# Pre-LayerNorm relational GNN layer with edge-type messages and residual segment sum

A Trainium2 kernel in raw Bass, and a series of changes to it. Each change is traced through the code, then its result is given.

The kernel normalises 98 node tiles of 128 rows: the vector engine computes the statistics, the scalar engine applies scale, shift and Relu, and the tensor engine transposes each tile and multiplies it by all four edge-type weights. The biased results go to a DRAM table, from which gpsimd gathers one row per edge into three rotating `messages` slots, using indices that the scalar engine stages in `row_stage`. For each superblock of eight edge tiles (195 full ones and a last one of three), the vector engine builds one-hot matrices for every node tile in the superblock's range and the tensor engine sums the messages into alternating halves of `ps_sum`. One pass later `add_sums` adds the finished half to `acc`, which holds the residual `x`. Counting semaphores order everything, several of them with starting increments that stand for buffers free at the outset.

## The reference

~~~python
import numpy as np
import jax
import jax.numpy as jnp
def _softmax(x, axis=-1):
    return jax.nn.softmax(x, axis=axis)
def _gelu(x):
    return jax.nn.gelu(x, approximate=True)
def _silu(x):
    return jax.nn.silu(x)
def _sigmoid(x):
    return jax.nn.sigmoid(x)
def _layernorm(x, axis=-1, eps=1e-05):
    m = jnp.mean(x, axis=axis, keepdims=True)
    v = jnp.var(x, axis=axis, keepdims=True)
    return (x - m) / jnp.sqrt(v + eps)
def _scatter_add(tgt, idx, src, axis=0):
    return tgt.at[idx].add(src)
def _segment_sum(src, seg, n):
    return jax.ops.segment_sum(src, seg, n)
kernel_name = 'mk_gnn_preln_d1_gnn_r8_4a04e2'
def setup_inputs(seed: int=0):
    np.random.seed(seed)
    _w = jnp.asarray
    def _rec_inputs():
        import jax
        import jax.numpy as jnp
        _gk = jax.random.key(seed)
        x = -0.0003713 + 1 * jax.random.normal(jax.random.fold_in(_gk, 1), (12500, 128), jnp.float32)
        src = jax.random.randint(jax.random.fold_in(_gk, 2), (200000,), 0, 12500, jnp.int32)
        dst = jnp.minimum((12500 * jax.random.uniform(jax.random.fold_in(_gk, 3), (200000,)) ** 2.0).astype(jnp.int32), 99999)
        _o = jnp.argsort(dst, stable=True)
        src = src[_o]
        dst = dst[_o]
        edge_type_4 = jax.random.randint(jax.random.fold_in(_gk, 12), (200000,), 0, 4, jnp.int32)
        return (x, src, dst, edge_type_4)
    x, src, dst, edge_type_4 = _rec_inputs()
    def _L0_gnn_setup():
        import jax, jax.numpy as jnp
        import numpy as np
        N_NODES = 12500
        N_EDGES = 75000
        IN_FEATS = 128
        OUT_FEATS = 128
        N_ETYPES = 4
        key = jax.random.key(seed)
        k_x, k_ei, k_et, k_w, k_b = jax.random.split(key, 5)
        x = jax.random.normal(k_x, (N_NODES, IN_FEATS), dtype=jnp.float32)
        edge_index = jax.random.randint(k_ei, (2, N_EDGES), 0, N_NODES, dtype=jnp.int64)
        edge_types = jax.random.randint(k_et, (N_EDGES,), 0, N_ETYPES, dtype=jnp.int64)
        W = jax.random.normal(k_w, (N_ETYPES, IN_FEATS, OUT_FEATS), dtype=jnp.float32) * (1.0 / np.sqrt(IN_FEATS))
        b = jax.random.normal(k_b, (N_ETYPES, OUT_FEATS), dtype=jnp.float32) * 0.01
        return {'x': x, 'edge_index': edge_index, 'edge_types': edge_types, 'W': W, 'b': b}
    _L0_gnn_all = _L0_gnn_setup()
    _L0_gnn_in = {k: v for k, v in _L0_gnn_all.items() if k in ('W', 'b')}
    del _L0_gnn_all
    return {'x': x, 'src': src, 'dst': dst, 'edge_type_4': edge_type_4, 'L0_gnn_W': _L0_gnn_in['W'], 'L0_gnn_b': _L0_gnn_in['b']}
def reference(x, src, dst, edge_type_4, L0_gnn_W, L0_gnn_b):
    import jax
    import jax.numpy as jnp
    def _L0_gnn_ref(x, edge_index, edge_types, W, b):
        import jax, jax.numpy as jnp
        import numpy as np
        N_NODES = 12500
        N_EDGES = 75000
        IN_FEATS = 128
        OUT_FEATS = 128
        N_ETYPES = 4
        N = x.shape[0]
        src, dst = (edge_index[0], edge_index[1])
        xs = x[src]
        msgs = jnp.zeros((xs.shape[0], W.shape[2]), dtype=x.dtype)
        for i in range(W.shape[0]):
            mask = (edge_types == i)[:, None]
            msgs = msgs + jnp.where(mask, xs @ W[i] + b[i], 0.0)
        out = jax.ops.segment_sum(msgs, dst, num_segments=N)
        return out
    edge_index = jnp.stack([src, dst])
    h = jnp.maximum(_layernorm(x, axis=-1), 0.0)
    x = x + _L0_gnn_ref(h, edge_index, edge_type_4, L0_gnn_W, L0_gnn_b)
    return x
_drawn_inputs = setup_inputs
def setup_inputs(seed=0):
    import zlib
    import numpy as np
    out = dict(_drawn_inputs(seed))
    spreads = {}
    factors = {'L0_gnn_b': 2.754}
    for name, (base, spread) in spreads.items():
        noise = np.random.default_rng([zlib.crc32(name.encode()), seed]).standard_normal(out[name].shape)
        drawn = base * np.exp(spread * noise) if base else spread * noise
        out[name] = jnp.asarray(drawn.astype(out[name].dtype))
    for name, factor in factors.items():
        out[name] = (out[name] * factor).astype(out[name].dtype)
    return out
~~~

## The kernel

This version passes the check below.

~~~python
import concourse.bass as bass
import numpy as np
from concourse import mybir
F32 = mybir.dt.float32
I32 = mybir.dt.int32
ALU = mybir.AluOpType
ACT = mybir.ActivationFunctionType
AX = mybir.AxisListType
P = 128
EPS = 1e-5
SB_TILES = 8
SLOTS = 3
GROUP = 14
def gnn_program(nc, x, src, dst, etype, w, b, out, table):
    n_nodes, d = x.shape
    n_edges = src.shape[0]
    n_types = w.shape[0]
    assert d == P
    node_tiles = -(-n_nodes // P)
    full_node_tiles = n_nodes // P
    node_tail = n_nodes - full_node_tiles * P
    edge_tiles = -(-n_edges // P)
    full_edge_tiles = n_edges // P
    edge_tail = n_edges - full_edge_tiles * P
    chunks = -(-edge_tiles // P)
    full_chunks = full_edge_tiles // P
    tail_rows = full_edge_tiles - full_chunks * P
    sb_per_chunk = P // SB_TILES
    full_sbs = edge_tiles // SB_TILES
    last_tiles = edge_tiles - full_sbs * SB_TILES
    assert full_sbs % SLOTS == 0 and last_tiles and edge_tail and node_tail
    assert node_tiles % GROUP == 0 and GROUP % 2 == 0
    groups = node_tiles // GROUP
    ydim = n_types * d
    pad_dst = node_tiles * P - 1
    assert pad_dst >= n_nodes
    def sb(name, shape, dt=F32):
        return nc.alloc_sbuf_tensor(name, shape, dt)
    def ps(name, shape):
        return nc.alloc_psum_tensor(name, shape, F32)
    def sem(name):
        return nc.alloc_semaphore(name)
    acc = sb("acc", [P, node_tiles, d])
    table_row = sb("table_row", [P, chunks, P], I32)
    dst_col = sb("dst_col", [P, chunks, P])
    ident = sb("ident", [P, P])
    node_iota = sb("node_iota", [P, P])
    tile_base = sb("tile_base", [P, node_tiles])
    src_rows = sb("src_rows", [P, chunks, P], I32)
    type_rows = sb("type_rows", [P, chunks, P], I32)
    dst_rows = sb("dst_rows", [P, chunks, P], I32)
    row_f = sb("row_f", [P, chunks, P])
    dst_f = sb("dst_f", [P, chunks, P])
    lohi = sb("lohi", [P, 2, chunks])
    lohi_sb = sb("lohi_sb", [chunks, 2, sb_per_chunk], I32)
    ranges_by_chunk = sb("ranges_by_chunk", [chunks, sb_per_chunk, 4], I32)
    ranges = sb("ranges", [1, chunks, sb_per_chunk * 4], I32)
    w_sb = sb("w_sb", [d, n_types, d])
    bias = sb("bias", [P, ydim])
    stats = sb("stats", [P, GROUP, 6])
    mean_var = sb("mean_var", [P, groups, GROUP, 2])
    std = sb("std", [P, groups, GROUP])
    rstd = sb("rstd", [P, groups, GROUP])
    shift = sb("shift", [P, groups, GROUP])
    eps = sb("eps", [P, 1])
    h = sb("h", [P, 2, d])
    h_t = sb("h_t", [P, 2, P])
    y = sb("y", [P, 2, 2, ydim])
    row_stage = sb("row_stage", [P, SLOTS, SB_TILES], I32)
    messages = sb("messages", [P, SLOTS, SB_TILES, d])
    onehot = sb("onehot", [P, SB_TILES, P])
    ps_t = ps("ps_t", [P, 2, 512])
    ps_y = ps("ps_y", [P, 2, 512])
    ps_sum = ps("ps_sum", [P, 2, 512])
    loaded_dst = sem("loaded_dst")
    loaded_src = sem("loaded_src")
    loaded_w = sem("loaded_w")
    loaded_x = [sem(f"loaded_x{g}") for g in range(groups)]
    consts = sem("consts")
    chain = sem("chain")
    pads_set = sem("pads_set")
    acc_pad_set = sem("acc_pad_set")
    rows_f_ready = sem("rows_f_ready")
    transposed = sem("transposed")
    untransposed = sem("untransposed")
    ranges_made = sem("ranges_made")
    ranges_ready = sem("ranges_ready")
    stats_ready = sem("stats_ready")
    std_ready = sem("std_ready")
    norm_ready = sem("norm_ready")
    h_ready = sem("h_ready")
    h_transposed = sem("h_transposed")
    h_t_ready = sem("h_t_ready")
    y_done = sem("y_done")
    y_ready = sem("y_ready")
    y_stored = [sem(f"y_stored{k}") for k in range(2)]
    stage_ready = sem("stage_ready")
    slot_free = [sem(f"slot_free{k}") for k in range(SLOTS)]
    gathered = [sem(f"gathered{k}") for k in range(SLOTS)]
    onehot_ready = sem("onehot_ready")
    half_free = sem("half_free")
    pair_added = sem("pair_added")
    slots_taken = sem("slots_taken")
    stored = sem("stored")
    flat_ranges = ranges[:, :, :].rearrange("p c s -> p (c s)")
    flat_rows = table_row[:, :, :].rearrange("p c t -> p (c t)")
    flat_dst = dst_col[:, :, :].rearrange("p c t -> p (c t)")
    flat_acc = acc[:, :, :].rearrange("p n f -> p (n f)")
    chunk_edges = P * P
    n_transposes = 2 * chunks + 2
    def halves(tiles):
        return (0, -(-tiles // 2)), (-(-tiles // 2), tiles)
    def load_range(eng, s):
        regs = [eng.alloc_register(f"{eng.engine.name}_{n}_{nc.next_id()}") for n in ("lo", "hi")]
        eng.reg_load(regs, flat_ranges[0:1, bass.ds(s * 4, 2)])
        return (eng.snap(regs[0], min_val=0, max_val=node_tiles - 1),
                eng.snap(regs[1], min_val=1, max_val=node_tiles), regs)
    with nc.Block() as block:
        @block.sync
        def _(sp):
            for n, (rows, dram, signal) in enumerate(((dst_rows, dst, loaded_dst), (src_rows, src, loaded_src),
                                                      (type_rows, etype, loaded_src))):
                sp.dma_start(rows[:, 0:full_chunks, :],
                             dram[0:full_chunks * chunk_edges].rearrange("(c r e) -> r c e", r=P, e=P)).then_inc(signal, 16)
                at = full_chunks * chunk_edges
                sp.wait_ge(pads_set, n + 1)
                sp.dma_start(rows[0:tail_rows, full_chunks, :],
                             dram[at:at + tail_rows * P].rearrange("(r e) -> r e", e=P)).then_inc(signal, 16)
                at += tail_rows * P
                sp.dma_start(rows[tail_rows:tail_rows + 1, full_chunks, 0:edge_tail],
                             dram[at:at + edge_tail].rearrange("(r e) -> r e", r=1)).then_inc(signal, 16)
            sp.wait_ge(ranges_made, 1)
            sp.dma_start(ranges[:, :, :], ranges_by_chunk[:, :, :].rearrange("c s k -> c (s k)")).then_inc(ranges_ready, 16)
            with sp.Fori(0, node_tiles // 4) as i:
                for k in range(2):
                    sp.wait_ge(y_ready, i * 4 + (2 * (k + 1) + 2))
                    at = i * 4 + 2 * k
                    sp.dma_start(table[bass.ds(at * P, 2 * P), :].rearrange("(n p) f -> p n f", p=P),
                                 y[:, k, :, :]).then_inc(y_stored[k], 16)
            for k in range(node_tiles % 4 // 2):
                at = node_tiles - 2
                sp.wait_ge(y_ready, node_tiles + 2)
                sp.dma_start(table[at * P:node_tiles * P, :].rearrange("(n p) f -> p n f", p=P),
                             y[:, k, :, :]).then_inc(y_stored[k], 16)
            sp.wait_ge(stored, 1)
            half = full_node_tiles // 2
            for a, z in ((0, half), (half, full_node_tiles)):
                sp.dma_start(out[a * P:z * P, :].rearrange("(n p) f -> p n f", p=P), acc[:, a:z, :]).then_inc(stored, 16)
            sp.dma_start(out[full_node_tiles * P:n_nodes, :], acc[0:node_tail, full_node_tiles, :]).then_inc(stored, 16)
            sp.wait_ge(stored, 1 + 3 * 16)
        @block.gpsimd
        def _(pool):
            pool.iota(node_iota[:, :], pattern=[[1, P]], base=0, channel_multiplier=0,
                      allow_small_or_imprecise_dtypes=True).then_inc(consts, 1)
            pool.iota(tile_base[:, :], pattern=[[P, node_tiles]], base=0, channel_multiplier=0,
                      allow_small_or_imprecise_dtypes=True).then_inc(consts, 1)
            pool.memset(ident[:, :], 0.0).then_inc(consts, 1)
            pool.wait_ge(consts, 3)
            pool.affine_select(out=ident[:, :], in_=ident[:, :], compare_op=ALU.not_equal, fill=1.0,
                               base=0, pattern=[[-1, P]], channel_multiplier=1).then_inc(consts, 1)
            pool.wait_ge(y_stored[0], 16 * (node_tiles // 4 + node_tiles % 4 // 2))
            pool.wait_ge(y_stored[1], 16 * (node_tiles // 4))
            def gather(k, tiles):
                for t in range(tiles):
                    pool.indirect_dma_start(
                        messages[:, k, t, :], None, table.rearrange("n (t f) -> (n t) f", f=d),
                        bass.IndirectOffsetOnAxis(ap=row_stage[:, k, t:t + 1], axis=0)).then_inc(gathered[k], 16)
            with pool.Fori(0, full_sbs // SLOTS) as i:
                for k in range(SLOTS):
                    pool.wait_ge(stage_ready, i * SLOTS + (k + 1))
                    pool.wait_ge(slot_free[k], i + 1)
                    pool.sem_inc(slots_taken, 1)
                    gather(k, SB_TILES)
            pool.wait_ge(stage_ready, full_sbs + 1)
            pool.wait_ge(slot_free[0], full_sbs // SLOTS + 1)
            gather(0, last_tiles)
        @block.scalar
        def _(act):
            act.dma_start(w_sb[:, :, :], w.rearrange("t i o -> i t o")).then_inc(loaded_w, 16)
            act.dma_start(bias[:, :], b.rearrange("(a t) o -> a (t o)", a=1).broadcast_to([P, ydim])).then_inc(loaded_w, 16)
            for g in range(groups):
                n = GROUP if g < groups - 1 else GROUP - 1
                act.dma_start(acc[:, g * GROUP:g * GROUP + n, :],
                              x[g * GROUP * P:(g * GROUP + n) * P, :].rearrange("(n p) f -> p n f", p=P)
                              ).then_inc(loaded_x[g], 16)
            act.wait_ge(acc_pad_set, 1)
            act.dma_start(acc[0:node_tail, full_node_tiles, :], x[full_node_tiles * P:n_nodes, :]).then_inc(loaded_x[-1], 16)
            with act.Fori(0, groups) as g:
                act.wait_ge(stats_ready, g + 1)
                nc.scalar.activation(std[:, bass.ds(g, 1), :], mean_var[:, bass.ds(g, 1), :, 1], ACT.Sqrt,
                                     bias=eps[:, 0:1]).then_inc(std_ready, 1)
                act.wait_ge(norm_ready, g + 1)
                with act.Fori(0, GROUP // 2) as i:
                    for k in range(2):
                        n = g * GROUP + i * 2 + k
                        act.wait_ge(h_transposed, n)
                        nc.scalar.activation(h[:, k, :], flat_acc[:, bass.ds(n * d, d)], ACT.Relu,
                                             bias=shift[:, bass.ds(g, 1), bass.ds(i * 2 + k, 1)],
                                             scale=rstd[:, bass.ds(g, 1), bass.ds(i * 2 + k, 1)]).then_inc(h_ready, 1)
                        act.wait_ge(h_transposed, n + 1)
                        act.wait_ge(y_done, n)
                        nc.scalar.copy(h_t[:, k, :], ps_t[:, k, 0:P]).then_inc(h_t_ready, 1)
            with act.Fori(0, full_sbs // SLOTS) as i:
                for k in range(SLOTS):
                    act.wait_ge(gathered[k], i * (16 * SB_TILES))
                    nc.scalar.copy(row_stage[:, k, :],
                                   flat_rows[:, bass.ds((i * SLOTS + k) * SB_TILES, SB_TILES)]).then_inc(stage_ready, 1)
            act.wait_ge(gathered[0], full_sbs // SLOTS * 16 * SB_TILES)
            nc.scalar.copy(row_stage[:, 0, 0:last_tiles],
                           flat_rows[:, full_sbs * SB_TILES:edge_tiles]).then_inc(stage_ready, 1)
        @block.vector
        def _(dve):
            links = [0]
            def link(ins):
                links[0] += 1
                ins.then_inc(chain, 1)
                dve.wait_ge(chain, links[0])
            nc.vector.memset(dst_rows[:, full_chunks, :], pad_dst).then_inc(pads_set, 1)
            nc.vector.memset(src_rows[:, full_chunks, :], 0).then_inc(pads_set, 1)
            nc.vector.memset(type_rows[:, full_chunks, :], 0).then_inc(pads_set, 1)
            nc.vector.memset(acc[:, full_node_tiles, :], 0.0).then_inc(acc_pad_set, 1)
            nc.vector.memset(ranges_by_chunk[:, :, :], 0)
            link(nc.vector.memset(eps[:, :], EPS))
            dve.wait_ge(loaded_dst, 3 * 16)
            nc.vector.tensor_copy(dst_f[:, :, :], dst_rows[:, :, :]).then_inc(rows_f_ready, 1)
            nc.vector.tensor_reduce(lohi[:, 0, :], dst_rows[:, :, :], AX.X, ALU.min).then_inc(rows_f_ready, 1)
            nc.vector.tensor_reduce(lohi[:, 1, :], dst_rows[:, :, :], AX.X, ALU.max).then_inc(rows_f_ready, 1)
            dve.wait_ge(loaded_src, 6 * 16)
            nc.vector.scalar_tensor_tensor(out=row_f[:, :, :], in0=src_rows[:, :, :], scalar=float(n_types),
                                           in1=type_rows[:, :, :], op0=ALU.mult, op1=ALU.add).then_inc(rows_f_ready, 1)
            for m, (op, out_) in enumerate(((ALU.min, lohi_sb[:, 0, :]), (ALU.max, lohi_sb[:, 1, :]))):
                dve.wait_ge(transposed, m + 1)
                ins = nc.vector.tensor_reduce(out_, ps_t[0:chunks, m, 0:P].rearrange("c (s t) -> c s t", t=SB_TILES),
                                              AX.X, op)
                ins.then_inc(untransposed, 1)
            dve.wait_ge(untransposed, 2)
            link(nc.vector.tensor_scalar(lohi_sb[:, :, :], lohi_sb[:, :, :], P.bit_length() - 1, None,
                                         ALU.arith_shift_right))
            nc.vector.tensor_copy(ranges_by_chunk[:, :, 0], lohi_sb[:, 0, :])
            nc.vector.tensor_scalar_add(ranges_by_chunk[:, :, 1], lohi_sb[:, 1, :], 1.0).then_inc(ranges_made, 1)
            for c in range(chunks):
                dve.wait_ge(transposed, 3 + 2 * c)
                nc.vector.tensor_copy(table_row[:, c, :], ps_t[:, 0, 0:P]).then_inc(untransposed, 1)
                dve.wait_ge(transposed, 4 + 2 * c)
                nc.vector.tensor_copy(dst_col[:, c, :], ps_t[:, 1, 0:P]).then_inc(untransposed, 1)
            dve.sem_inc(y_ready, 2)
            dve.wait_ge(loaded_w, 32)
            for g in range(groups):
                dve.wait_ge(loaded_x[g], 16 if g < groups - 1 else 32)
                for n in range(GROUP):
                    nc.vector.bn_stats(stats[:, n, :], acc[:, g * GROUP + n, :]).then_inc(chain, 1)
                links[0] += GROUP
                dve.wait_ge(chain, links[0])
                for n in range(GROUP):
                    ins = nc.vector.bn_aggr(mean_var[:, g, n, :], stats[:, n, :])
                    ins.then_inc(chain, 1)
                links[0] += GROUP
                dve.wait_ge(chain, links[0])
                dve.sem_inc(stats_ready, 1)
                dve.wait_ge(std_ready, g + 1)
                link(nc.vector.reciprocal(rstd[:, g, :], std[:, g, :]))
                nc.vector.scalar_tensor_tensor(out=shift[:, g, :], in0=mean_var[:, g, :, 0], scalar=-1.0,
                                               in1=rstd[:, g, :], op0=ALU.mult, op1=ALU.mult).then_inc(norm_ready, 1)
                for n in range(g * GROUP, (g + 1) * GROUP):
                    k = n // 2 % 2
                    dve.wait_ge(y_done, n + 2)
                    if n % 2 == 0 and n >= 4:
                        dve.wait_ge(y_stored[k], 16 * (n // 4))
                    nc.vector.tensor_tensor(y[:, k, n % 2, :], ps_y[:, n % 2, 0:ydim], bias[:, :],
                                            ALU.add).then_inc(y_ready, 1)
            q_reg = dve.alloc_register("dve_pair")
            before_reg = dve.alloc_register("dve_tile_before")
            dve.reg_mov(q_reg, 0)
            dve.reg_mov(before_reg, 0)
            dve.wait_ge(consts, 4)
            dve.wait_ge(ranges_ready, 16)
            link(nc.vector.memset(ps_sum[:, 1, 0:d], 0.0))
            def add_sums(parity, tile):
                dst_ap = flat_acc[:, bass.ds(tile * d, d)]
                return nc.vector.tensor_tensor(dst_ap, dst_ap, ps_sum[:, bass.ds(parity, 1), 0:d], ALU.add)
            def superblock(s, tiles):
                lo, hi, regs = load_range(dve, s)
                with dve.Fori(lo, hi) as j:
                    q = dve.snap(q_reg, min_val=0, max_val=1 << 20)
                    before = dve.snap(before_reg, min_val=0, max_val=node_tiles - 1)
                    for half, (a, z) in enumerate(halves(tiles)):
                        dve.wait_ge(half_free, q * 2 + (half + 1))
                        nc.vector.scalar_tensor_tensor(
                            out=onehot[:, a:z, :],
                            in0=node_iota[:, :].unsqueeze(1).broadcast_to([P, z - a, P]),
                            scalar=tile_base[:, bass.ds(j, 1)],
                            in1=flat_dst[:, bass.ds(s * SB_TILES + a, z - a)].unsqueeze(2).broadcast_to([P, z - a, P]),
                            op0=ALU.add, op1=ALU.is_equal).then_inc(onehot_ready, 1)
                    dve.wait_ge(pair_added, q)
                    dve.wait_ge(half_free, q * 2 + 2)
                    add_sums((q + 1) % 2, before).then_inc(pair_added, 1)
                    dve.reg_mov(before_reg, j)
                    dve.reg_add(q_reg, q_reg, 1)
                for r in regs:
                    dve.free_register(r)
            with dve.Fori(0, full_sbs) as s:
                superblock(s, SB_TILES)
            superblock(full_sbs, last_tiles)
            q = dve.snap(q_reg, min_val=0, max_val=1 << 20)
            dve.wait_ge(pair_added, q)
            dve.wait_ge(half_free, q * 2 + 2)
            add_sums((q + 1) % 2, dve.snap(before_reg, min_val=0, max_val=node_tiles - 1)).then_inc(stored, 1)
        @block.tensor
        def _(pe):
            pe.wait_ge(consts, 4)
            pe.wait_ge(rows_f_ready, 3)
            for m in range(2):
                nc.tensor.transpose(ps_t[0:chunks, m, 0:P], lohi[:, m, :], ident[:, :]).then_inc(transposed, 1)
            pe.wait_ge(rows_f_ready, 4)
            for c in range(chunks):
                for m, rows in enumerate((row_f, dst_f)):
                    pe.wait_ge(untransposed, 2 * c + m + 1)
                    nc.tensor.transpose(ps_t[:, m, 0:P], rows[:, c, :], ident[:, :]).then_inc(transposed, 1)
            pe.wait_ge(untransposed, n_transposes)
            pe.wait_ge(loaded_w, 32)
            def project(n, k):
                pe.wait_ge(h_t_ready, n + 1)
                pe.wait_ge(y_ready, n + 1)
                nc.tensor.matmul(ps_y[:, k, 0:ydim], h_t[:, k, :], w_sb[:, :, :].rearrange("i t o -> i (t o)"),
                                 start=True, stop=True).then_inc(y_done, 1)
            def transpose_h(n, k):
                pe.wait_ge(h_ready, n + 1)
                nc.tensor.transpose(ps_t[:, k, 0:P], h[:, k, :], ident[:, :]).then_inc(h_transposed, 1)
            pe.sem_inc(y_done, 1)
            with pe.Fori(0, node_tiles // 2) as i:
                for k in range(2):
                    n = i * 2 + k
                    transpose_h(n, k)
                    project(n, k)
            q_reg = pe.alloc_register("pe_pair")
            pe.reg_mov(q_reg, 0)
            pe.wait_ge(ranges_ready, 16)
            for k in range(SLOTS):
                pe.sem_inc(slot_free[k], 1)
            pe.sem_inc(half_free, 2)
            def superblock(s, k, tiles, needed):
                lo, hi, regs = load_range(pe, s)
                with pe.Fori(lo, hi):
                    q = pe.snap(q_reg, min_val=0, max_val=1 << 20)
                    parity = q % 2
                    pe.wait_ge(gathered[k], needed)
                    pe.wait_ge(pair_added, q)
                    for half, (a, z) in enumerate(halves(tiles)):
                        pe.wait_ge(onehot_ready, q * 2 + (half + 1))
                        for t in range(a, z):
                            ins = nc.tensor.matmul(ps_sum[:, bass.ds(parity, 1), 0:d], onehot[:, t, :],
                                                   messages[:, k, t, :], start=(t == 0), stop=(t == tiles - 1))
                        ins.then_inc(half_free, 1)
                    pe.reg_add(q_reg, q_reg, 1)
                pe.wait_ge(half_free, pe.snap(q_reg, min_val=0, max_val=1 << 20) * 2 + 2)
                pe.sem_inc(slot_free[k], 1)
                for r in regs:
                    pe.free_register(r)
            with pe.Fori(0, full_sbs // SLOTS) as i:
                for k in range(SLOTS):
                    superblock(i * SLOTS + k, k, SB_TILES, i * (16 * SB_TILES) + 16 * SB_TILES)
            superblock(full_sbs, 0, last_tiles, full_sbs // SLOTS * 16 * SB_TILES + 16 * last_tiles)
_INS = ["x", "src", "dst", "edge_type_4", "L0_gnn_W", "L0_gnn_b"]
def kernel(**inputs):
    import concourse.bacc as _bacc
    from concourse.bass_utils import run_bass_kernel_spmd as _run
    nc = _bacc.Bacc("TRN2", target_bir_lowering=False, num_devices=1)
    arrays, args = {}, []
    for name in _INS:
        a = np.ascontiguousarray(inputs[name])
        arrays[f"in_{name}"] = a
        args.append(nc.dram_tensor(f"in_{name}", a.shape, mybir.dt.from_np(a.dtype), kind="ExternalInput").ap())
    n_nodes, d = inputs["x"].shape
    n_types = inputs["L0_gnn_W"].shape[0]
    args.append(nc.dram_tensor("out", (n_nodes, d), F32, kind="ExternalOutput").ap())
    rows = -(-n_nodes // P) * P
    args.append(nc.dram_tensor("message_table", (rows, n_types * d), F32).ap())
    gnn_program(nc, *args)
    r = _run(nc, [arrays], core_ids=[0])
    return r.results[0]["out"]
~~~

## The check

Each version is built for the chip and then run in the instruction-level simulator with its race detector on. The run must end, and the outputs must be finite and agree with the reference within bounds. A version can fail by a data race (a PSUM bank conflict among them), a semaphore race, a deadlock, NaN or inf, wrong values, a read of memory that it has not written, or a refusal by the build. The simulator fills memory that was never written with NaN and refuses most reads of bytes that still belong to an earlier tile.

## Change 1, to the kernel above

~~~diff
--- before.py
+++ after.py
@@ -172,7 +172,6 @@
                     pool.sem_inc(slots_taken, 1)
                     gather(k, SB_TILES)
             pool.wait_ge(stage_ready, full_sbs + 1)
-            pool.wait_ge(slot_free[0], full_sbs // SLOTS + 1)
             gather(0, last_tiles)
         @block.scalar
         def _(act):
@@ -193,19 +192,19 @@
                 with act.Fori(0, GROUP // 2) as i:
                     for k in range(2):
                         n = g * GROUP + i * 2 + k
-                        act.wait_ge(h_transposed, n)
+                        act.wait_ge(h_transposed, n + 1)
                         nc.scalar.activation(h[:, k, :], flat_acc[:, bass.ds(n * d, d)], ACT.Relu,
                                              bias=shift[:, bass.ds(g, 1), bass.ds(i * 2 + k, 1)],
                                              scale=rstd[:, bass.ds(g, 1), bass.ds(i * 2 + k, 1)]).then_inc(h_ready, 1)
-                        act.wait_ge(h_transposed, n + 1)
-                        act.wait_ge(y_done, n)
+                        act.wait_ge(h_transposed, n + 2)
+                        act.wait_ge(y_done, n + 1)
                         nc.scalar.copy(h_t[:, k, :], ps_t[:, k, 0:P]).then_inc(h_t_ready, 1)
             with act.Fori(0, full_sbs // SLOTS) as i:
                 for k in range(SLOTS):
-                    act.wait_ge(gathered[k], i * (16 * SB_TILES))
+                    act.wait_ge(slot_free[k], i + 1)
                     nc.scalar.copy(row_stage[:, k, :],
                                    flat_rows[:, bass.ds((i * SLOTS + k) * SB_TILES, SB_TILES)]).then_inc(stage_ready, 1)
-            act.wait_ge(gathered[0], full_sbs // SLOTS * 16 * SB_TILES)
+            act.wait_ge(slot_free[0], full_sbs // SLOTS + 1)
             nc.scalar.copy(row_stage[:, 0, 0:last_tiles],
                            flat_rows[:, full_sbs * SB_TILES:edge_tiles]).then_inc(stage_ready, 1)
         @block.vector
@@ -263,7 +262,7 @@
                                                in1=rstd[:, g, :], op0=ALU.mult, op1=ALU.mult).then_inc(norm_ready, 1)
                 for n in range(g * GROUP, (g + 1) * GROUP):
                     k = n // 2 % 2
-                    dve.wait_ge(y_done, n + 2)
+                    dve.wait_ge(y_done, n + 3)
                     if n % 2 == 0 and n >= 4:
                         dve.wait_ge(y_stored[k], 16 * (n // 4))
                     nc.vector.tensor_tensor(y[:, k, n % 2, :], ps_y[:, n % 2, 0:ydim], bias[:, :],
@@ -274,7 +273,7 @@
             dve.reg_mov(before_reg, 0)
             dve.wait_ge(consts, 4)
             dve.wait_ge(ranges_ready, 16)
-            link(nc.vector.memset(ps_sum[:, 1, 0:d], 0.0))
+            nc.vector.memset(ps_sum[:, 1, 0:d], 0.0).then_inc(pair_added, 1)
             def add_sums(parity, tile):
                 dst_ap = flat_acc[:, bass.ds(tile * d, d)]
                 return nc.vector.tensor_tensor(dst_ap, dst_ap, ps_sum[:, bass.ds(parity, 1), 0:d], ALU.add)
@@ -291,7 +290,7 @@
                             scalar=tile_base[:, bass.ds(j, 1)],
                             in1=flat_dst[:, bass.ds(s * SB_TILES + a, z - a)].unsqueeze(2).broadcast_to([P, z - a, P]),
                             op0=ALU.add, op1=ALU.is_equal).then_inc(onehot_ready, 1)
-                    dve.wait_ge(pair_added, q)
+                    dve.wait_ge(pair_added, q + 1)
                     dve.wait_ge(half_free, q * 2 + 2)
                     add_sums((q + 1) % 2, before).then_inc(pair_added, 1)
                     dve.reg_mov(before_reg, j)
@@ -302,7 +301,7 @@
                 superblock(s, SB_TILES)
             superblock(full_sbs, last_tiles)
             q = dve.snap(q_reg, min_val=0, max_val=1 << 20)
-            dve.wait_ge(pair_added, q)
+            dve.wait_ge(pair_added, q + 1)
             dve.wait_ge(half_free, q * 2 + 2)
             add_sums((q + 1) % 2, dve.snap(before_reg, min_val=0, max_val=node_tiles - 1)).then_inc(stored, 1)
         @block.tensor
@@ -326,7 +325,8 @@
             def transpose_h(n, k):
                 pe.wait_ge(h_ready, n + 1)
                 nc.tensor.transpose(ps_t[:, k, 0:P], h[:, k, :], ident[:, :]).then_inc(h_transposed, 1)
-            pe.sem_inc(y_done, 1)
+            pe.sem_inc(h_transposed, 1)
+            pe.sem_inc(y_done, 2)
             with pe.Fori(0, node_tiles // 2) as i:
                 for k in range(2):
                     n = i * 2 + k
@@ -344,7 +344,7 @@
                     q = pe.snap(q_reg, min_val=0, max_val=1 << 20)
                     parity = q % 2
                     pe.wait_ge(gathered[k], needed)
-                    pe.wait_ge(pair_added, q)
+                    pe.wait_ge(pair_added, q + 1)
                     for half, (a, z) in enumerate(halves(tiles)):
                         pe.wait_ge(onehot_ready, q * 2 + (half + 1))
                         for t in range(a, z):
~~~

The change adds starting increments to `h_transposed`, `y_done` and `pair_added`, raises waits on them by one, makes the scalar engine wait on `slot_free` instead of `gathered`, and drops the last `slot_free[0]` wait on gpsimd. Two things are to be checked: whether every raised wait still counts the same finished instruction, and whether `slot_free[k]` implies that the gathers have finished reading `row_stage`.

`h_transposed` now starts at 1, `y_done` at 2 instead of 1, and the `ps_sum` memset gives `pair_added` its first count. The activation's `n + 1` therefore means n transposes, the copy's `n + 2` means n + 1 transposes, and its `y_done` of `n + 1` means n - 1 projections. The vector engine's `n + 3` means n + 1 projections. `pair_added` at `q + 1` means the memset and the adds of passes 0 to q - 1, so pass 0 still waits for the memset. Every raised wait names the same finished instruction. The starting increments of `h_transposed` and `y_done` precede the projection loop and need no activation, and the memset precedes the first superblock.

`slot_free[k]` is 1 plus one per finished superblock on slot `k`. A superblock makes at least one pass, because `hi` is the maximum tile plus one, and each pass waits on `gathered[k]`. After round i - 1 that count is i * 128, eight gathers of 16, so `slot_free[k]` at `i + 1` implies that `row_stage` has been read. `stage_ready` at 196 stands behind `slot_free[0]` at 66, the dropped wait's count.

Verdict: it passes the check.

Result: the version passed the check.

## Change 2, to the kernel above

~~~diff
--- before.py
+++ after.py
@@ -274,7 +274,7 @@
             dve.reg_mov(before_reg, 0)
             dve.wait_ge(consts, 4)
             dve.wait_ge(ranges_ready, 16)
-            link(nc.vector.memset(ps_sum[:, 1, 0:d], 0.0))
+            nc.vector.memset(ps_sum[:, 1, 0:d], 0.0).then_inc(pair_added, 1)
             def add_sums(parity, tile):
                 dst_ap = flat_acc[:, bass.ds(tile * d, d)]
                 return nc.vector.tensor_tensor(dst_ap, dst_ap, ps_sum[:, bass.ds(parity, 1), 0:d], ALU.add)
~~~

The change makes the `ps_sum` memset increment `pair_added` in place of its `link` on `chain`, and leaves every wait on `pair_added` as it was. Two things are to be checked: whether the tensor engine's `pair_added` wait keeps its matmuls off a `ps_sum` half that `add_sums` still reads, and whether the wait before `add_sums` covers the previous `add_sums` write to `acc`.

The memset now supplies the first count of `pair_added`. Matmul pair q writes half `q % 2`, which the `add_sums` of pass q - 1 reads. `pe.wait_ge(pair_added, q)` is met by the memset and passes 0 to q - 2, so it no longer covers that read. The matmuls also wait for `onehot_ready` at `q * 2 + (half + 1)`, and that one-hot is queued behind the add in the strict-FIFO vector queue, so this place is still ordered.

Before `add_sums` the vector engine waits for `pair_added` at `q`. In pass 0 that is 0, true at once, and `half_free` at 2 is met by the starting increment. `add_sums` then reads half (0 + 1) % 2 = 1, which the memset wrote, and no wait covers the memset. Two one-hot builds stand between them, and the Trainium skill's VectorE page found one intervening instruction enough in the cases it measured, but the detector asks for a wait.

From pass 1 the wait also misses the previous add to `acc`. Pass 0 comes first, so the race is on `ps_sum`.

Verdict: it fails with a data race.

Result: the version failed with a data race.

~~~text
RaceCondition: Single-core race (core 0)
READ(ps_sum) without proper synchronization with prior op WRITE(ps_sum) which is DVE instruction #350, but this READ is only synchronized with DVE instructions through #347.
Prior Instruction I-934 : DVE Memset wait:S[ranges_ready]>=16 out=[dt.float32@ps_sum_set+512:[[1024, 128], [1, 128]]] mode=Const constant=0  update:S[pair_added]++1
Current Instruction I-990 : DVE TensorTensor out=[dt.float32@acc_set:R[DVE_tmp_995][[12544, 128], [1, 128]]] in=[dt.float32@acc_set:R[DVE_tmp_995][[12544, 128], [1, 128]], dt.float32@ps_sum_set:R[DVE_tmp_1005][[1024, 128], [1, 128]]] op=AluOpType.add  update:S[pair_added]++1
~~~

## Change 3, on top of change 1

~~~diff
--- before.py
+++ after.py
@@ -168,7 +168,6 @@
             with pool.Fori(0, full_sbs // SLOTS) as i:
                 for k in range(SLOTS):
                     pool.wait_ge(stage_ready, i * SLOTS + (k + 1))
-                    pool.wait_ge(slot_free[k], i + 1)
                     pool.sem_inc(slots_taken, 1)
                     gather(k, SB_TILES)
             pool.wait_ge(stage_ready, full_sbs + 1)
~~~

The change removes the `slot_free[k]` wait from the gpsimd gather loop, leaving the `stage_ready` wait ahead of each `gather`. Two things are to be checked: whether `stage_ready` at that count implies that the matmuls have finished reading `messages` slot `k`, and whether `row_stage` slot `k` stays unchanged until the gathers that read it have completed.

`stage_ready` is incremented only by the scalar engine's copies into `row_stage`, one per superblock in order. The count `i * SLOTS + (k + 1)` is therefore the copy of round i for slot `k`. That copy stands behind `act.wait_ge(slot_free[k], i + 1)`. The tensor engine raises `slot_free[k]` once at the start and once per superblock on that slot, after `half_free` has reached `q * 2 + 2`. `half_free` starts at 2 and gains two per pass from the last matmul of each half, so that value means all matmuls of the superblock are done. The matmuls that read `messages` slot `k` in round i - 1 have finished before gpsimd issues the next gather.

The next copy into `row_stage[:, k, :]` waits for `slot_free[k]` at i + 2. That needs the superblock of round i, which makes at least one pass and waits for `gathered[k]` at i * 128 + 128. No other gathers on the slot have been issued, so this is the full count of all eight, 16 each. The indices stay unchanged until the gathers using them complete.

Verdict: it passes the check.

Result: the version passed the check.

## Change 4, to the kernel above

~~~diff
--- before.py
+++ after.py
@@ -340,10 +340,10 @@
             pe.sem_inc(half_free, 2)
             def superblock(s, k, tiles, needed):
                 lo, hi, regs = load_range(pe, s)
+                pe.wait_ge(gathered[k], needed)
                 with pe.Fori(lo, hi):
                     q = pe.snap(q_reg, min_val=0, max_val=1 << 20)
                     parity = q % 2
-                    pe.wait_ge(gathered[k], needed)
                     pe.wait_ge(pair_added, q)
                     for half, (a, z) in enumerate(halves(tiles)):
                         pe.wait_ge(onehot_ready, q * 2 + (half + 1))
~~~

The change moves the tensor engine's `gathered[k]` wait in `superblock` from inside the node-tile loop to just before it. Two things are to be checked: whether one wait for `needed` orders the gathers before the `messages` reads of every pass of the loop, and whether no later gather can write slot `k` until `slot_free[k]` is raised after the last pass.

`gathered[k]` only grows, and `needed` does not depend on the pass: for round i it is `i * (16 * SB_TILES) + 16 * SB_TILES`, or i * 128 + 128. Eight gathers at 16 each raise it from i * 128 to exactly that, so the value means all eight have landed. The Trainium skill's DMA page says that only the full increment shows this. The wait stands ahead of `with pe.Fori(lo, hi)` on the engine that issues the matmuls, so every `messages` read in every pass comes behind it. For the last superblock `needed` is 65 * 128 + 48 = 8368, which three more gathers supply.

The next gather into slot `k` stands behind `pool.wait_ge(slot_free[k], i + 1)` for its own round, or `slot_free[0]` at 66 for the last one. `pe.sem_inc(slot_free[k], 1)` comes after the loop and after `half_free` at `q * 2 + 2`, which counts two matmul halves for every pass. The slot is not rewritten between passes. Only the loop's entry and the register reads of `q` and `parity` stood between the new place of the wait and the old one on the first pass, so no new circle of waits arises.

Verdict: it passes the check.

Result: the version passed the check.

## Change 5, to the kernel above

~~~diff
--- before.py
+++ after.py
@@ -197,8 +197,8 @@
                         nc.scalar.activation(h[:, k, :], flat_acc[:, bass.ds(n * d, d)], ACT.Relu,
                                              bias=shift[:, bass.ds(g, 1), bass.ds(i * 2 + k, 1)],
                                              scale=rstd[:, bass.ds(g, 1), bass.ds(i * 2 + k, 1)]).then_inc(h_ready, 1)
-                        act.wait_ge(h_transposed, n + 1)
-                        act.wait_ge(y_done, n)
+                        act.wait_ge(h_transposed, n + 2)
+                        act.wait_ge(y_done, n + 1)
                         nc.scalar.copy(h_t[:, k, :], ps_t[:, k, 0:P]).then_inc(h_t_ready, 1)
             with act.Fori(0, full_sbs // SLOTS) as i:
                 for k in range(SLOTS):
~~~

The change raises by one the two waits, on `h_transposed` and `y_done`, that precede the scalar engine's copy of `ps_t` into `h_t`. Two things are to be checked: whether `y_done` can reach `n + 1` before `project` has received this copy, and whether `h_transposed` can reach `n + 2` before the scalar engine issues its next activation into `h`.

`pe.sem_inc(y_done, 1)` starts `y_done` at 1, and each projection adds 1. The value `n + 1` is therefore n projections, 0 to n - 1. Projection n - 1 needs copy n - 1, which the scalar engine issues one step earlier. At n = 0 the starting increment alone meets the wait, so this count is reachable without the copy it guards.

`h_transposed` has no starting increment; only `transpose_h` raises it. At n = 0 the scalar engine issues its activation, `h_ready` becomes 1, and transpose 0 brings `h_transposed` to 1. The scalar engine then waits for 2 before copying `ps_t` into `h_t`. A second count needs transpose 1, which waits for `h_ready` at 2 from an activation that lies behind this very copy.

The tensor engine runs `project(0, 0)` before transpose 1, and `project` first waits for `h_t_ready` at 1. Only the blocked copy supplies that. The tensor engine waits for the copy and the copy waits for the tensor engine; the vector engine, needing `y_done` at 2 with 1 present, stops too.

Verdict: it deadlocks.

Result: the version deadlocked.

~~~text
DeadlockException: Deadlock detected!
simulate(): machine quiescent with 9 timeline(s) still parked — deadlock:
  Core 0: PE waits for ACT, ACT waits for PE.
  The program has branches, so an instruction said to be still to come may never run.
  Core 0: PE is stuck at I-1170 (EventSemaphore, just before kernel.py:324): h_t_ready (Sem124) is 0 and must be >= 1. ACT I-290 (TensorCopy, kernel.py:202) would add 1, but comes 1 instruction after I-288, where ACT is stuck; 1 more instruction would add to it.
  Core 0: ACT is stuck at I-288 (RegisterAlu, just before kernel.py:202): h_transposed (Sem123) is 1 and must be >= 2. PE I-1168 (Matmult, kernel.py:328) adds 1 on each pass of its loop, and PE is stuck in that loop at I-1170; 1 more instruction would add to it.
[cut]
~~~

## Change 6, to the kernel above

~~~diff
--- before.py
+++ after.py
@@ -291,7 +291,7 @@
                             scalar=tile_base[:, bass.ds(j, 1)],
                             in1=flat_dst[:, bass.ds(s * SB_TILES + a, z - a)].unsqueeze(2).broadcast_to([P, z - a, P]),
                             op0=ALU.add, op1=ALU.is_equal).then_inc(onehot_ready, 1)
-                    dve.wait_ge(pair_added, q)
+                    dve.wait_ge(pair_added, q + 1)
                     dve.wait_ge(half_free, q * 2 + 2)
                     add_sums((q + 1) % 2, before).then_inc(pair_added, 1)
                     dve.reg_mov(before_reg, j)
~~~

The change raises from `q` to `q + 1` the `pair_added` wait that precedes `add_sums` in the vector engine's `superblock` loop. Two things are to be checked: whether the increments issued before that point can bring `pair_added` to `q + 1`, and whether the tensor engine's unchanged wait for `q` protects the `ps_sum` half that `add_sums` reads.

`pair_added` starts at 0, and its only increments come from `add_sums(...).then_inc(pair_added, 1)` in this loop; the memset of `ps_sum` is ordered through `link` on `chain` and adds nothing to it. On reaching the wait in pass q, the vector engine has issued q of these adds. In pass 0 it has issued none, yet the wait asks for 1. The only instruction that can supply the count is the `add_sums` two lines further down on the same engine, so the vector engine waits for itself.

The tensor engine's `pe.wait_ge(pair_added, q)` means the adds of passes 0 to q - 1. Pass q - 1 reads half `q % 2`, the half that pair q overwrites, so the unchanged wait does protect it.

Both one-hots of pass 0 are issued before the stuck wait, since `half_free` starts at 2, so the tensor engine completes pair 0. At pair 1 it needs `pair_added` at 1 and stops. Slots are then no longer freed, gpsimd and the scalar engine run out of slots, and the sync engine waits for `stored` forever.

Verdict: it deadlocks.

Result: the version deadlocked.

~~~text
DeadlockException: Deadlock detected!
simulate(): machine quiescent with 5 timeline(s) still parked — deadlock:
  Core 0: DVE waits for an instruction of its own.
  The program has branches, so an instruction said to be still to come may never run.
  Core 0: DVE is stuck at I-992 (EventSemaphore, just before kernel.py:280): pair_added (Sem138) is 0 and must be >= 1. DVE I-993 (TensorTensor, kernel.py:280) would add 1, but comes 3 instructions after this wait, on the same engine; 1 more instruction would add to it.
  Core 0: SP is stuck at I-100 (DMACopy, kernel.py:148): stored (Sem140) is 0 and must be >= 1. DVE I-1077 (TensorTensor, kernel.py:280) would add 1, but comes 27 instructions after I-992, where DVE is stuck; 3 more instructions would add to it.
[cut]
~~~

## Change 7, on top of change 3

~~~diff
--- before.py
+++ after.py
@@ -191,7 +191,7 @@
                 with act.Fori(0, GROUP // 2) as i:
                     for k in range(2):
                         n = g * GROUP + i * 2 + k
-                        act.wait_ge(h_transposed, n + 1)
+                        act.wait_ge(h_transposed, n)
                         nc.scalar.activation(h[:, k, :], flat_acc[:, bass.ds(n * d, d)], ACT.Relu,
                                              bias=shift[:, bass.ds(g, 1), bass.ds(i * 2 + k, 1)],
                                              scale=rstd[:, bass.ds(g, 1), bass.ds(i * 2 + k, 1)]).then_inc(h_ready, 1)
~~~

The change lowers from `n + 1` to `n` the `h_transposed` wait that precedes the scalar engine's Relu activation into `h`. Two things are to be checked: whether the transpose that last read `h[:, k, :]` has completed when the activation overwrites that slot, and whether `transpose_h` overwrites `ps_t[:, k, 0:P]` only after the earlier copy into `h_t` has read it.

In the version it starts from, `pe.sem_inc(h_transposed, 1)` puts the count at 1 before the first transpose. A wait for `n` is then n - 1 finished transposes, 0 to n - 2. Activation n writes slot `k`, which is n % 2, and the transpose that last read this slot is n - 2, exactly the last one counted. For n = 0 and n = 1 no earlier tile has used the slot. Ahead of activation n the scalar engine has also passed the wait before copy n - 1, which asks for (n - 1) + 2 = n + 1, or n transposes. The overwritten slot has been read.

`transpose_h(n, k)` writes `ps_t[:, k, 0:P]`, last read by copy n - 2. The tensor engine comes to it after `project(n - 1, ...)`, which waits for `h_t_ready` at n, meaning copies 0 to n - 1 are complete. Copy n - 2 is among them. For the first two tiles, `pe.wait_ge(untransposed, n_transposes)` covers the 28 earlier reads of `ps_t` by the vector engine. Neither order rests on the lowered wait, and a lower count can block nothing.

Verdict: it passes the check.

Result: the version passed the check.
